# A change to a kernel

A Trainium2 kernel in raw Bass. Each change is traced through the code before it is run; then its result is given, and at the end why.

## The inputs

From the reference program:

~~~python
kernel_name = 'mk_gnn_resnorm_d2_gnn_r8_70e4b8'
~~~

The reference program's inputs, by name, type and shape:

~~~text
x: float32 [12500, 16]
src: int32 [400000]
dst: int32 [400000]
edge_type_8: int32 [400000]
L0_gnn_W1: float32 [8, 16, 16]
L0_gnn_root1: float32 [16, 16]
L0_gnn_b1: float32 [16]
L0_gnn_W2: float32 [8, 16, 16]
L0_gnn_root2: float32 [16, 16]
L0_gnn_b2: float32 [16]
L1_gnn_W1: float32 [64, 32]
L1_gnn_b1: float32 [64]
L1_gnn_W2: float32 [16, 64]
L1_gnn_b2: float32 [16]
~~~

## The kernel

This version passes the check below. Parts that the changes do not touch are left out, as marked.

~~~python
import numpy as np
import concourse.bass as bass
from concourse import mybir
from contextlib import ExitStack
P = 128
N, D, R, E = 12500, 16, 8, 400000
TG = 25
GE = P * TG
NG = E // GE
UNITS = [(0, 13), (13, 25)]
UMAX = 13
W = 128
NB = -(-N // P)
NP = NB * P
NW = NP // W
NACC = NP + W
CB = 7
CN = CB * P
# ... lines 19 to 24 stand in the diff
NCH = sum(len(c) for c in CHUNKS)
SPAN = 7
NBS = NB + SPAN - 1
QUADS = [(j, min(j + 4, TG)) for j in range(0, TG, 4)]
NQ = len(QUADS)
VSPLIT = 16
PER_TABLE = [[len(range(k, b - a, NT)) for k in range(NT)] for a, b in UNITS]
T_GROUP = [sum(p[k] for p in PER_TABLE) for k in range(NT)]
GR = 500 // TG
ROWS = -(-NG // GR)
assert GE * NG == E and NC * CB == NB and NG % 2 == 1
class Chain:
    def __init__(self, eng, sem):
        self.eng, self.sem, self.n = eng, sem, 0
    def do(self, ins):
        ins.then_inc(self.sem, 1)
        self.n += 1
    def wait(self, but=0):
        if self.n > but:
            self.eng.wait_ge(self.sem, self.n - but)
    def restart(self):
        if self.n:
            self.wait()
            self.eng.sem_clear(self.sem)
            self.n = 0
def each_group(eng, body, last=NG):
    with eng.Fori(0, last // 2) as h:
        for b in range(2):
            body(h * 2 + b, b, h)
    if last % 2:
        body(last - 1, 0, last // 2)
def build(nc, x, src, dst, et, l0w1, l0r1, l0b1, l0w2, l0r2, l0b2, l1w1, l1b1, l1w2, l1b2, out):
# ... lines 57 to 61 left out
    with ctx:
        def sb(name, shape, dt=f32):
            return ctx.enter_context(nc.sbuf_tensor(name, shape, dt))
        def sem(name):
            return ctx.enter_context(nc.semaphore(name))
        def sems(tag, names, pairs=""):
            s = {n: sem(f"{tag}_{n}") for n in names.split()}
            s.update({n: [sem(f"{tag}_{n}{k}") for k in range(2)] for n in pairs.split()})
            return s
        def carver(t):
            at = [0]
            def carve(*shape, dt=f32):
                size = int(np.prod(shape))
                words = size if dt != bf16 else -(-size // 2)
                v = t[:, at[0]:at[0] + words]
                at[0] += words
                assert at[0] <= t.shape[1], (at, t.shape)
                if dt != f32:
                    v = v.bitcast(dt)[:, 0:size]
                if len(shape) == 1:
                    return v
                names = "abcd"[:len(shape)]
# ... lines 84 to 90 stand in the diff
        src_i, dst_i, typ_i = (edges[:, k * NG * TG:(k + 1) * NG * TG].bitcast(i32).rearrange("p (g j) -> p g j", j=TG)
                               for k in range(3))
        fields = edges[:, 0:2 * NG * TG].bitcast(bf16).rearrange("p (g j f) -> p g j f", j=TG, f=4)
        LO, BLK, DST, TYP = range(4)
        src_s = edges[:, 2 * NG * TG:3 * NG * TG].bitcast(i32).rearrange("p (g j) -> p g j", j=TG)
        agg = sb("agg", [P, NACC])
        big = sb("big", [P, NACC])
        cnt = big[0:R, :]
        work = sb("work", [P, 6620])
        ident = sb("ident", [P, P])
        iota_w = sb("iota_w", [P, P])
        iota_r = sb("iota_r", [P, R])
        before = sb("before", [P, P])
# ... lines 104 to 109 stand in the diff
        dump = sb("dump", [P, 1])
        first_i = sb("first_i", [1, NG], i32)
        first_f = sb("first_f", [1, NG])
        base_tab = sb("base_tab", [P, NG + NW])
# ... lines 114 to 119 stand in the diff
        x_node = sb("x_node", [P, NB, D])
        wide_node = sb("wide_node", [P, NBS, D])
        h_node = wide_node[:, 0:NB, :]
        deg = sb("deg", [P, NB])
# ... lines 124 to 126 left out
        xs_c = sb("xs_c", [P, CB, D])
        xT_c = sb("xT_c", [ROW, CN])
        red = sb("red", [P, 2])
        red_all = sb("red_all", [P, 2])
# ... lines 131 to 137 stand in the diff
        typ_hot = carve(UMAX, R)
        rel = carve(UMAX)
        lo_hot = carve(TG, P, dt=bf16)
        blk_hot = carve(TG, NB, dt=bf16)
        es = [carve(3, TG, dt=i32) for _ in range(2)]
        lo_i, hi_i, rk_i = (carve(TG, dt=i32) for _ in range(3))
        neg, within, rank = (carve(TG) for _ in range(3))
# ... lines 145 to 153 left out
        carve = carver(big)
# ... lines 155 to 160 left out
        g_hid = [carve(4 * P) for _ in range(2)]
        msum = [carve(UMAX, D) for _ in range(2)]
        idx_o = [carve(UMAX, dt=i32) for _ in range(2)]
        idx_s = [carve(UMAX, dt=i32) for _ in range(2)]
# ... lines 165 to 189 stand in the diff
        ps_E = [bank[3], bank[4]]
        ps_xT = [bank[5], bank[6]]
        ps_o = bank[7]
# ... lines 193 to 200 stand in the diff
            sem(n) for n in "s_red s_redall s_flag s_tick s_vch s_ach".split())
# ... lines 202 to 218 stand in the diff
            return ap.rearrange("(b p) d -> p b d", p=P)
        @block.sync
        def _(sp):
            loads = []
            def load(o, i):
                sp.dma_start(o, i, allow_slow_non_contiguous=True).then_inc(s_loaded, 16)
                loads.append(1)
            sp.dma_start(first_i[0:1, :], dst.rearrange("(o g e) -> o g e", o=1, e=GE)[:, :, 0],
                         allow_slow_non_contiguous=True).then_inc(s_first, 16)
# ... lines 228 to 231 left out
            for k, (w, r, b) in enumerate(((l0w1, l0r1, l0b1), (l0w2, l0r2, l0b2))):
                load(wrel[k][:, :], w.rearrange("r d f -> (r d) f"))
                load(root[k][0:D, :], r)
                load(root[k][D:ROW, :], b.rearrange("(o f) -> o f", o=1))
            w1T = l1w1.rearrange("h k -> k h")
# ... lines 237 to 248 stand in the diff
                    sp.dma_start(o, i.rearrange(groups, p=P, j=TG)).then_inc(s_orig[n], 16)
            sp.wait_ge(s_flag, 1)
            fast = sp.value_load(flag_i[0:1, 0:1], min_val=0, max_val=1)
            with sp.If(fast == 1):
# ... lines 253 to 259 left out
                sp.dma_start(block_table[:, 0:TG], row_i.rearrange("p (g j) -> p g j", j=TG)).then_inc(so["blk"], 16)
# ... lines 261 to 263 left out
            sp.dma_start(blocks(h_table), h_node).then_inc(s_htab, 16)
            sp.wait_ge(s_flag, 2)
            fast2 = sp.value_load(flag_i[0:1, 1:2], min_val=0, max_val=1)
            with sp.If(fast2 == 1):
                sp.sem_inc(s_tick, 1)
# ... lines 269 to 284 stand in the diff
                    sp.dma_start(tab[k].rearrange("p (b d) -> p b d", d=D), blocks(sums[k][0:NP, :])).then_inc(s_sums, 16)
            sp.wait_ge(s_out, 1)
            sp.dma_start(blocks(out[0:(NB - 1) * P, :]), x_node[:, 0:NB - 1, :]).then_inc(s_out, 16)
            sp.dma_start(out[(NB - 1) * P:N, :], x_node[0:N - (NB - 1) * P, NB - 1, :]).then_inc(s_out, 16)
            sp.wait_ge(s_out, 33)
        LOADED = 16 * NLOAD
        @block.gpsimd
        def _(pool):
# ... lines 293 to 308 left out
            def gather(to, table, at):
                return pool.indirect_dma_start(out=to, out_offset=None, in_=table,
                                               in_offset=bass.IndirectOffsetOnAxis(ap=at, axis=0))
            def rows_general(s, table):
                with pool.Fori(0, NG) as g:
                    for u, (a, b) in enumerate(UNITS):
                        pool.wait_ge(s["xfree"][u], g + 1)
                        pool.sem_inc(s_tick, 1)
                        nc.gpsimd.tensor_copy(idx[u][:, 0:b - a], src_i[:, g, a:b]).then_inc(s["idx"], 1)
                        pool.wait_ge(s["idx"], 2 * g + (u + 1))
# ... lines 319 to 325 stand in the diff
                    if indices is None:
                        pool.wait_ge(s["es"][b], 48 * h + 48)
                        pool.sem_inc(s_tick, 1)
                    at = es[b][:, 0, :] if indices is None else indices[:, g, :]
                    nc.gpsimd.tensor_copy(idx[b][:, :], at).then_inc(s["idx"], 1)
# ... lines 331 to 341 stand in the diff
                rows_general(gen[0], x)
            pool.wait_ge(s_flag, 2)
# ... lines 344 to 352 stand in the diff
                pool.wait_ge(s_xtab, 32)
                def gather_unit(u, g):
                    a, b = UNITS[u]
                    pool.wait_ge(gs["xfree"][u], g + 1)
                    pool.sem_inc(s_tick, 1)
                    nc.gpsimd.tensor_copy(idx_s[u], src_i[:, g, a:a + b - a] if b - a == UMAX else src_i[:, g, a - 1:b]
                                          ).then_inc(gs["idx"], 1)
                    nc.gpsimd.tensor_copy(idx_d[u], dst_i[:, g, a:b] if b - a == UMAX else dst_i[:, g, a - 1:b]
                                          ).then_inc(gs["idx"], 1)
                    pool.wait_ge(gs["idx"], 4 * g + (2 * u + 2))
# ... lines 363 to 370 stand in the diff
                    pool.sem_inc(s_tick, 1)
                    pool.wait_ge(gs["idxo"], 2 * g + (u + 1))
                    pool.sem_inc(s_tick, 1)
                    for j in range(b - a):
                        k = j % NT
                        if j >= NT:
                            done = (PER_TABLE[0][k] if u else 0) + j // NT
                            pool.wait_ge(s_table[k], 16 * T_GROUP[k] * g + 16 * done)
                            pool.sem_inc(s_tick, 1)
# ... lines 380 to 394 left out
                for u in range(2):
                    scatter_unit(u, NG - 1)
                    scattered(u, NG - 1)
                pool.sem_inc(s_end, 1)
        @block.vector
# ... lines 400 to 405 stand in the diff
            dve.sem_inc(s_zeroed, 1)
            dve.wait_ge(s_iota, 7)
            band = node_buf[0:R, 0:P]
            ch.do(V.tensor_scalar(before[:, :], ident[:, :], 0.0, None, ALU.is_lt))
# ... lines 410 to 414 left out
            ch.do(V.tensor_scalar(expand[:, :], expand[:, :], 0.0, None, ALU.is_ge))
            dve.wait_ge(s_first, 16)
            ch.do(V.tensor_copy(first_f[0:1, :], first_i[0:1, :]))
            ch.wait()
# ... lines 419 to 435 stand in the diff
            off = work[:, 0:part]
            def flag(k, greatest, extra=None):
# ... lines 438 to 458 left out
            def one_hot(o, values, n, width, grid):
                return V.tensor_tensor(o, values.unsqueeze(2).to_broadcast([P, n, width]),
                                       grid.unsqueeze(1).to_broadcast([P, n, width]), ALU.is_equal)
# ... lines 462 to 464 left out
            def drain(base, count, s_acc, rows, counts):
                dve.wait_ge(s_acc, count)
                acc = agg[0:rows, bass.ds(base, W)]
                ch.do(V.tensor_tensor(acc, acc, ps_acc[0:rows, 0:W], ALU.add))
                if counts:
                    acc = cnt[:, bass.ds(base, W)]
                    ch.do(V.tensor_tensor(acc, acc, ps_cnt[0:R, 0:W], ALU.add))
# ... lines 472 to 502 left out
            def relational_and_sort():
                def group(g, b, h):
                    half = h
# ... lines 506 to 522 left out
                    base = dve.value_load(first_i[0:1, bass.ds(g, 1)], min_val=0, max_val=N - 1)
# ... lines 524 to 565 left out
                dve.sem_inc(so["rows"], 1)
# ... lines 567 to 579 left out
            def relational_sorted():
                def group(g, b, h):
                    base = dve.value_load(first_i[0:1, bass.ds(g, 1)], min_val=0, max_val=N - 1)
# ... lines 583 to 592 left out
            def nodes(phase):
                with dve.Fori(0, NC) as i:
# ... lines 595 to 599 left out
                    half = CN // 2
                    for h in range(2):
                        last = V.tensor_tensor(agg_c[:, h * half:(h + 1) * half], agg[:, bass.ds(i * CN + h * half, half)],
# ... lines 603 to 617 left out
            def wide(s):
                return s[:, :].unsqueeze(2).to_broadcast(full)
# ... lines 620 to 658 left out
            def reflections(n, v, xu, mu, t1, t2, t3, small, q):
# ... lines 660 to 708 left out
            def sheaf_unit(u, a, n, g, done):
# ... lines 710 to 731 left out
                v, xu, mu = g_vv[:, 0:n], g_xw[:, 0:n], g_msg[u][:, 0:n]
                xs = xx[u][:, 0:n, :].rearrange("p n (s r) -> p n s r", s=2)
                V.tensor_tensor(v.rearrange("p n s d -> p n (s d)"),
                                ps_v[:, 0:n * 2 * D].rearrange("p (n d) -> p n d", d=2 * D),
                                b_out[:, :].unsqueeze(1).to_broadcast([P, n, 2 * D]), ALU.add).then_inc(gs["vfree"], 1)
                dve.wait_ge(gs["gat"][u], g * (32 * n) + 32 * n)
                V.tensor_tensor(xu, xs[:, :, :, 0:D], xs[:, :, :, D:ROW].to_broadcast([P, n, 2, D]),
                                ALU.mult).then_inc(gs["xfree"][u], 1)
                dve.wait_ge(gs["xfree"][u], g + 2)
                reflections(n, v, xu, mu, g_m1[:, 0:n], g_m2[:, 0:n], g_m3[:, 0:n], g_small, g_qv[:, 0:n])
                ch.wait()
# ... lines 743 to 797 stand in the diff
            with dve.If(fast == 1):
                relational_and_sort()
# ... lines 800 to 805 left out
            dve.sem_inc(s_nodes, 1)
# ... lines 807 to 839 left out
        def _(act):
            A = nc.scalar
            ch = Chain(act, s_ach)
            def one_hot(o, negated, done):
                for j in range(TG):
                    ch.do(A.activation(o[:, j, :], iota_w[:, :], ACT.Square, bias=negated[:, j:j + 1]))
                ch.wait()
                A.activation(o, o, ACT.Relu, bias=1.0, scale=-1.0).then_inc(done, 1)
# ... lines 848 to 870 left out
            for phase in range(2):
                node = (x_node, wide_node)[phase]
# ... lines 873 to 875 left out
                with act.Fori(0, NC) as i:
# ... lines 877 to 881 left out
                    A.copy(xT_c[0:D, 4 * P:CN], ps_xT[1][0:D, 0:CN - 4 * P]).then_inc(s_xTc, 1)
            tmp = agg[:, 0:NB * D].rearrange("p (b d) -> p b d", d=D)
            act.wait_ge(s_exp, 1)
            A.activation(tmp, h_node, ACT.Exp).then_inc(s_act, 1)
            A.activation(deg[:, :], deg[:, :], ACT.Sqrt).then_inc(s_act, 1)
            act.wait_ge(s_exp, 2)
            A.activation(stat[1][:, :], stat[1][:, :], ACT.Ln).then_inc(s_act, 1)
            act.wait_ge(s_exp, 3)
            A.activation(stat[1][:, :], stat[1][:, :], ACT.Sqrt).then_inc(s_act, 1)
# ... lines 891 to 929 stand in the diff
                    for u, (a, b) in enumerate(UNITS):
                        nch = len(CHUNKS[u])
                        for s in range(nch + 1):
                            if s < nch:
                                m = (CHUNKS[u][s][1] - CHUNKS[u][s][0]) * P
                                act.wait_ge(gs["tr"], NCH * g + (done + s + 1))
                                A.copy(g_xT[s % 2][0:2 * ROW, 0:m], ps_t[s % 2][0:2 * ROW, 0:m]).then_inc(gs["xt"], 1)
                            if s > 0:
# ... lines 938 to 942 left out
                                A.activation(g_hid[c % 2][:, 0:m], ps_h[c % 2][:, 0:m], ACT.Relu,
                                             bias=b_hid[:, 0:1]).then_inc(gs["hs"], 1)
# ... lines 945 to 953 left out
        def _(pe):
            mm = nc.tensor.matmul
            def wait(s, value):
                pe.wait_ge(s, value)
                pe.sem_inc(s_tick, 1)
# ... lines 959 to 1040 left out
            def hidden_layers(tiles, s, rows, xT, hid, at, n0, n_all, v_at, v_wait):
                nch = len(tiles)
                for k in range(nch + 2):
                    if k < nch:
                        ca, cb = tiles[k]
                        for j in range(ca, cb):
                            last = nc.tensor.transpose(ps_t[k % 2][0:2 * ROW, (j - ca) * P:(j - ca + 1) * P],
                                                       rows[:, j, :], ident[:, :])
                        last.then_inc(s[at], 1)
                    if 0 < k <= nch:
                        c = k - 1
                        m = (tiles[c][1] - tiles[c][0]) * P
                        wait(s["xt"], n_all + (n0 + c + 1))
                        mm(ps_h[c % 2][:, 0:m], w_hid[:, :], xT[c % 2][0:2 * ROW, 0:m],
                           start=True, stop=True).then_inc(s["hp"], 1)
                    if k > 1:
                        c = k - 2
                        ca, cb = tiles[c]
                        wait(s["hs"], n_all + (n0 + c + 1))
                        if c == 0:
                            wait(s["vfree"], v_wait)
                        for j in range(ca, cb):
                            last = mm(v_at(j), hid[c % 2][:, (j - ca) * P:(j - ca + 1) * P], w_out[:, :], start=True, stop=True)
                        last.then_inc(s["vd"], 1)
            def sheaf_general():
                with pe.Fori(0, NG) as g:
                    done = 0
                    for u, (a, b) in enumerate(UNITS):
# ... lines 1069 to 1079 left out
                        wait(gs["msg"], 2 * g + (u + 1))
# ... lines 1081 to 1084 left out
                        with pe.Fori(0, NW) as w:
                            wait(gs["hot"], g * (2 * NW) + w + (u * NW + 1))
                            for j in range(n):
                                last = mm(ps_acc[0:D, 0:W], g_msg[u][:, j, 1, :], dst_hot[:, j, :], start=j == 0, stop=j == n - 1)
# ... lines 1089 to 1136 stand in the diff
            with pe.Else():
                relational_general(0)
            wait(s_nodes, 1)
# ... lines 1140 to 1173 left out
~~~

## The check

Each version is built for the chip and then run in the instruction-level simulator with its race detector on. The run must end, and the outputs must be finite and agree with the reference within bounds. A version can fail by a data race, a semaphore race, a deadlock, NaN or inf, wrong values, a read of memory that it has not written, or a refusal by the build. The simulator fills memory that was never written with NaN and refuses most reads of bytes that still belong to an earlier tile. The race detector takes semaphore waits and drains, with what follows from them, as order. Queue order serves between TensorE's matmuls and transposes, except in the row-tile case below; on another engine it does not order a compute instruction's write after an earlier compute instruction's read, whatever the distance. It also counts as data races, when nothing orders them, two engines on one PSUM bank and 32-partition quadrant, reads included; two matmuls from different row tiles of one tiling mode into one bank and quadrant; and two Pool instructions in which different Q7 cores both read or both write the same 16 partitions, the cores being counted from each operand's start partition. A wait on an engine's compute instruction covers its earlier compute instructions. Most reads of SBUF or PSUM bytes last written under another tensor's name are refused, padding included.

## Change 1, to the kernel above

~~~diff
--- before.py
+++ after.py
@@ -19,6 +19,9 @@
 NC = NB // CB
 HID = 64
 ROW = D + 1
+XS = 2 * D
+XY = XS + D
+XROW = XY + 3 * D // 2
 NT = 5
 TROWS = NP + P
 CHUNKS = [[(0, 4), (4, 8), (8, 12), (12, 13)], [(0, 4), (4, 8), (8, 12)]]
@@ -84,7 +87,9 @@
                 return v.rearrange(f"p ({' '.join(names)}) -> p {' '.join(names)}", **dict(zip(names, shape)))
             return carve
         h_table = nc.dram_tensor("h_table", [NP, D], f32).ap()
-        x1_table = nc.dram_tensor("x1_table", [TROWS, ROW], f32).ap()
+        x1_table = nc.dram_tensor("x1_table", [NP, XY], f32).ap()
+        win_table = nc.dram_tensor("win_table", [TROWS, XROW], f32).ap()
+        x1_plain = nc.dram_tensor("x1_plain", [NP, ROW], f32).ap()
         sums = [nc.dram_tensor(f"sums{k}", [TROWS, D], f32).ap() for k in range(NT)]
         block_table = nc.dram_tensor("block_table", [NG, 32], i32).ap()
         edges = sb("edges", [P, 3 * NG * TG])
@@ -104,6 +109,7 @@
         after = sb("after", [P, P])
         after_b = sb("after_b", [P, P], bf16)
         ones_b = sb("ones_b", [P, P], bf16)
+        ident_b = sb("ident_b", [P, P], bf16)
         earlier = sb("earlier", [P, TG, TG])
         expand = sb("expand", [R, P])
         ones = sb("ones", [P, P])
@@ -114,6 +120,8 @@
         wrel = [sb(f"wrel{k}", [P, D]) for k in range(2)]
         root = [sb(f"root{k}", [ROW, D]) for k in range(2)]
         w_hid = sb("w_hid", [2 * ROW, 2 * HID])
+        w_split = [sb(f"w_split{k}", [P, 2 * HID], bf16) for k in range(2)]
+        part_of = sb("part_of", [P, 4])
         b_hid = sb("b_hid", [2 * HID, 1])
         w_out = sb("w_out", [2 * HID, 2 * D])
         b_out = sb("b_out", [P, 2 * D])
@@ -131,7 +139,8 @@
         flag_f = sb("flag_f", [1, 2])
         flag_i = sb("flag_i", [1, 2], i32)
         idx = [sb(f"idx{b}", [P, TG], i32) for b in range(2)]
-        xx = [sb(f"xx{b}", [P, TG, 2 * ROW]) for b in range(2)]
+        xx_both = sb("xx_both", [P, 2 * TG * 2 * ROW])
+        xx = [xx_both[:, b * TG * 2 * ROW:(b + 1) * TG * 2 * ROW].rearrange("p (j r) -> p j r", r=2 * ROW) for b in range(2)]
         carve = carver(work)
         typ_x = carve(UMAX, R, D)
         dst_hot = carve(UMAX, W)
@@ -165,25 +174,35 @@
         idx_d = [carve(UMAX, dt=i32) for _ in range(2)]
         same, same_b = (carve(UMAX, P) for _ in range(2))
         tab = [big[:, k * NB * D:(k + 1) * NB * D] for k in range(NT)]
+        node_rows = big[:, 0:NB * XROW].rearrange("p (b f) -> p b f", f=XROW)
+        rest = big[:, NB * XROW:NB * (XROW + D)].rearrange("p (b d) -> p b d", d=D)
         carve = carver(big)
-        hot = [carve(TG, W) for _ in range(2)]
+        hot = [carve(TG, W, dt=bf16) for _ in range(2)]
         src_hot = carve(TG, P)
         msg_blk = carve(TG, SPAN, D)
         f_m1, f_m2 = (msg_blk.rearrange("p j s d -> p (j s d)")[:, k * TG * 2 * D:(k + 1) * TG * 2 * D].rearrange(
             "p (j s d) -> p j s d", s=2, d=D) for k in range(2))
+        w_four = big[:, 0:2 * HID]
+        w_rest = big[:, 2 * HID:4 * HID]
+        w_part = [big[:, (4 + k) * HID:(5 + k) * HID].bitcast(bf16) for k in range(3)]
         carve = carver(work)
-        f_vv, f_xw = (carve(TG, 2, D) for _ in range(2))
-        f_dT, f_xT, f_hid = ([carve(4 * P) for _ in range(2)] for _ in range(3))
+        f_vv = carve(TG, 2, D)
+        f_dT, f_xT = ([carve(4 * P, dt=bf16) for _ in range(2)] for _ in range(2))
+        f_hid = [carve(4 * P) for _ in range(2)]
         acc_odd = carve(NBS, D)
-        acc_src = [wide_node, acc_odd]
+        rows = [xx_both[:, 0:TG * (XY + D)].rearrange("p (j f) -> p j f", f=XY + D), carve(TG, XY + D)]
+        acc_w = carve(D)
+        msg_rest = carve(TG, D)
+        acc_src = [wide_node[:, :, :], acc_odd]
         carve = carver(node_buf)
         f_msg = carve(TG, 2, D)
         f_m3 = carve(TG, D)
         f_small = [carve(TG, 2) for _ in range(6)]
         f_qv = carve(TG)
         blk7 = [carve(TG, SPAN) for _ in range(2)]
-        f_neg = [carve(TG) for _ in range(2)]
-        xwin = [carve(ROW) for _ in range(2)]
+        f_neg = carve(TG)
+        xwin = [carve(XROW) for _ in range(2)]
+        msg_part = carve(TG, 3, D, dt=bf16)
         bank = [ctx.enter_context(nc.psum_tensor(f"bank{k}", [P, 512], f32)) for k in range(8)]
         ps_acc, ps_cnt, ps_hist = bank[0], bank[1], bank[2]
         ps_rank, ps_tot, ps_fld = bank[3], bank[4], bank[5]
@@ -193,8 +212,9 @@
         ps_t = [bank[1], bank[2]]
         ps_h = [bank[3], bank[4]]
         ps_v, ps_r, ps_s = bank[5], bank[6], bank[7]
-        ps_vv = [bank[5], bank[6]]
-        ps_x = bank[7]
+        ps_dT, ps_rT, ps_hid, ps_vv, ps_y = bank[1], bank[2], bank[3], [bank[4], bank[5]], bank[6]
+        ps_accw, ps_accT = bank[0][:, 0:D], bank[0][0:D, D:D + W]
+        ps_sum = [bank[7], ps_hid]
         s_iota, s_consts, s_zeroed, s_loaded, s_dst, s_first, s_row = (
             sem(n) for n in "s_iota s_consts s_zeroed s_loaded s_dst s_first s_row".split())
         s_red, s_redall, s_flag, s_tick, s_vch, s_ach = (
@@ -202,17 +222,17 @@
         s_orig = [sem(f"s_orig{k}") for k in range(2)]
         s_inv, s_E, s_aggc, s_xsc, s_xTp, s_xTc, s_node, s_hnode = (
             sem(n) for n in "s_inv s_E s_aggc s_xsc s_xTp s_xTc s_node s_hnode".split())
-        s_nodes, s_htab, s_ztab, s_xtab, s_exp, s_act, s_end, s_free, s_sums, s_out = (
-            sem(n) for n in "s_nodes s_htab s_ztab s_xtab s_exp s_act s_end s_free s_sums s_out".split())
+        s_nodes, s_htab, s_ztab, s_rows, s_xtab, s_exp, s_act, s_end, s_free, s_sums, s_out = (
+            sem(n) for n in "s_nodes s_htab s_ztab s_rows s_xtab s_exp s_act s_end s_free s_sums s_out".split())
         gen = [sems(f"gen{k}", "idx hot acc hhot hist", "xfree gat") for k in range(2)]
         so = sems("sort", "idx part hot acc nlo lohot hist blkhot tot totc base nrl rlhot fld fldps fldc rows rowsps blk",
                   "es esfree xfree gat")
         fa = sems("rel2", "idx part hot acc", "xfree gat")
         gs = sems("sheafg", "idx hot acc tr xt hp hs vd vfree rr rused same msg sp ms idxo", "xfree gat scat")
         s_table = [sem(f"s_table{k}") for k in range(NT)]
-        sh = sems("sheaf", "idx hot acc tr dt xd xdc ttr xt hp hs vd vfree neg srchot msg msgblk sc drained",
+        sh = sems("sheaf", "idx hot tr dt xd xdc ttr xt hp hs vd vfree neg srchot msg msgblk acc accc accT sc drained",
                   "xfree gat win winfree")
-        NLOAD = 24
+        NLOAD = 40
         block = ctx.enter_context(nc.Block())
         groups = "(g p j) -> p g j"
         def blocks(ap):
@@ -237,12 +257,16 @@
             for half, (a, b) in enumerate(((0, ROW), (ROW, 0))):
                 load(w_hid[a:a + D, half * HID:(half + 1) * HID], w1T[0:D, :])
                 load(w_hid[b:b + D, half * HID:(half + 1) * HID], w1T[D:2 * D, :])
+                for k in range(4):
+                    for end, i in enumerate((half, 1 - half)):
+                        load(w_four[end * 4 * D + k * D:end * 4 * D + (k + 1) * D, half * HID:(half + 1) * HID],
+                             w1T[i * D:(i + 1) * D, :])
                 load(b_hid[half * HID:(half + 1) * HID, :], l1b1.rearrange("(h o) -> h o", o=1))
                 load(w_out[half * HID:(half + 1) * HID, half * D:(half + 1) * D], l1w2.rearrange("d h -> h d"))
                 load(b_out[:, half * D:(half + 1) * D], l1b2.partition_broadcast(P))
             for k in range(NT):
                 load(sums[k].rearrange("(p f) d -> p (f d)", p=P), agg[:, 0:TROWS * D // P])
-            load(x1_table[NP:TROWS, :], agg[:, 0:ROW])
+            load(win_table[NP:TROWS, :], agg[:, 0:XROW])
             assert len(loads) == NLOAD, len(loads)
             def load_edges(n):
                 for k, (o, i) in enumerate(((src_i, src), (dst_i, dst), (typ_i, et))):
@@ -269,16 +293,19 @@
             with sp.Else():
                 load_edges(1)
             sp.wait_ge(s_ztab, 1)
-            sp.dma_start(blocks(x1_table[0:NP, :])[:, :, 0:D], x_node[:, :, :]).then_inc(s_xtab, 16)
-            sp.dma_start(blocks(x1_table[0:NP, :])[:, :, D], deg[:, :], allow_slow_non_contiguous=True).then_inc(s_xtab, 16)
             with sp.If(fast2 == 1):
+                sp.wait_ge(s_rows, 1)
+                sp.dma_start(blocks(x1_table), node_rows[:, :, 0:XY]).then_inc(s_xtab, 16)
+                sp.dma_start(blocks(win_table[0:NP, :]), node_rows).then_inc(s_xtab, 16)
                 sp.wait_ge(s_xtab, 32)
                 def window(g, b, h):
                     sp.wait_ge(sh["winfree"][b], h + 1)
                     base = sp.value_load(first_i[0:1, bass.ds(g, 1)], min_val=0, max_val=N - 1)
-                    sp.dma_start(xwin[b], x1_table[bass.ds(base, W), :]).then_inc(sh["win"][b], 16)
+                    sp.dma_start(xwin[b], win_table[bass.ds(base, W), :]).then_inc(sh["win"][b], 16)
                 each_group(sp, window)
             with sp.Else():
+                sp.dma_start(blocks(x1_plain)[:, :, 0:D], x_node[:, :, :]).then_inc(s_xtab, 16)
+                sp.dma_start(blocks(x1_plain)[:, :, D], deg[:, :], allow_slow_non_contiguous=True).then_inc(s_xtab, 16)
                 sp.wait_ge(s_end, 1)
                 sp.wait_ge(s_free, 1)
                 for k in range(NT):
@@ -319,7 +346,7 @@
                         pool.sem_inc(s_tick, 1)
                         for j in range(b - a):
                             gather(xx[u][:, j, 0:D], table, idx[u][:, j:j + 1]).then_inc(s["gat"][u], 16)
-            def rows_by_group(s, table, cols, indices):
+            def rows_by_group(s, table, cols, indices, to):
                 def group(g, b, h):
                     pool.wait_ge(s["xfree"][b], h + 1)
                     pool.sem_inc(s_tick, 1)
@@ -331,11 +358,11 @@
                     pool.wait_ge(s["idx"], g + 1)
                     pool.sem_inc(s_tick, 1)
                     for j in range(TG):
-                        gather(xx[b][:, j, 0:cols], table, idx[b][:, j:j + 1]).then_inc(s["gat"][b], 16)
+                        gather(to[b][:, j, 0:cols], table, idx[b][:, j:j + 1]).then_inc(s["gat"][b], 16)
                 each_group(pool, group)
             fast = pool.value_load(flag_i[0:1, 0:1], min_val=0, max_val=1)
             with pool.If(fast == 1):
-                rows_by_group(so, x, D, None)
+                rows_by_group(so, x, D, None, xx)
                 worst(2)
             with pool.Else():
                 pool.wait_ge(s_orig[0], 48)
@@ -344,9 +371,9 @@
             pool.wait_ge(s_htab, 16)
             fast2 = pool.value_load(flag_i[0:1, 1:2], min_val=0, max_val=1)
             with pool.If(fast2 == 1):
-                rows_by_group(fa, h_table, D, src_s)
+                rows_by_group(fa, h_table, D, src_s, xx)
                 pool.wait_ge(s_xtab, 32)
-                rows_by_group(sh, x1_table, ROW, src_s)
+                rows_by_group(sh, x1_table, XY, src_s, rows)
             with pool.Else():
                 pool.wait_ge(s_orig[1], 48)
                 rows_general(gen[1], h_table)
@@ -363,8 +390,8 @@
                     pool.sem_inc(s_tick, 1)
                     o = UMAX - (b - a)
                     for j in range(b - a):
-                        gather(xx[u][:, j, 0:ROW], x1_table, idx_s[u][:, o + j:o + j + 1]).then_inc(gs["gat"][u], 16)
-                        gather(xx[u][:, j, ROW:2 * ROW], x1_table, idx_d[u][:, o + j:o + j + 1]).then_inc(gs["gat"][u], 16)
+                        gather(xx[u][:, j, 0:ROW], x1_plain, idx_s[u][:, o + j:o + j + 1]).then_inc(gs["gat"][u], 16)
+                        gather(xx[u][:, j, ROW:2 * ROW], x1_plain, idx_d[u][:, o + j:o + j + 1]).then_inc(gs["gat"][u], 16)
                 def scatter_unit(u, g):
                     a, b = UNITS[u]
                     pool.wait_ge(gs["ms"], 2 * g + (u + 2))
@@ -400,6 +427,14 @@
         def _(dve):
             V = nc.vector
             ch = Chain(dve, s_vch)
+            def in_parts(v, parts, rest):
+                ch.do(V.tensor_copy(parts[0], v))
+                ch.wait()
+                ch.do(V.tensor_tensor(rest, v, parts[0], ALU.subtract))
+                ch.wait()
+                ch.do(V.tensor_copy(parts[1], rest))
+                ch.wait()
+                ch.do(V.tensor_tensor(parts[2], rest, parts[1], ALU.subtract))
             for t in (agg, big, x_node, w_hid, w_out, xT_c, ones, ones_b, deg):
                 ch.do(V.memset(t[:], 1.0 if t in (ones, ones_b, xT_c) else 0.0))
             ch.wait()
@@ -419,17 +454,41 @@
             ch.do(V.tensor_tensor(expand[:, :], expand[:, :], band, ALU.mult))
             ch.do(V.tensor_scalar(ident[:, :], ident[:, :], 0.0, None, ALU.is_equal))
             ch.wait()
+            ch.do(V.tensor_copy(ident_b[:, :], ident[:, :]))
+            ch.wait()
             for s in (gen[0], gen[1], so, fa, gs, sh):
                 for t in s["xfree"]:
                     dve.sem_inc(t, 1)
             for s in (s_node, gs["vd"], gs["vfree"], gs["rused"], gs["ms"], *gs["scat"], *so["esfree"],
-                      *sh["winfree"], sh["vd"], sh["vfree"], sh["sc"]):
+                      *sh["winfree"], sh["vfree"], sh["xdc"]):
                 dve.sem_inc(s, 1)
+            dve.sem_inc(sh["drained"], 2 * NQ)
             dve.sem_inc(s_consts, 1)
             dve.wait_ge(s_row, 1)
             ch.do(V.tensor_copy(base_tab[:, 0:NG], ps_acc[:, 0:NG]))
             dve.wait_ge(s_dst, 16)
             dve.wait_ge(s_loaded, LOADED)
+            in_parts(w_four, w_part, w_rest)
+            place, is_w3 = part_of[:, 0:1], part_of[:, 1:2]
+            ch.do(V.tensor_scalar(place, dump[:, 0:1], -float(NP), None, ALU.add))
+            ch.wait()
+            ch.do(V.tensor_scalar(part_of[:, 1:2], place, 3.0 * D, None, ALU.is_ge))
+            ch.do(V.tensor_scalar(part_of[:, 2:3], place, 4.0 * D, None, ALU.is_lt))
+            ch.do(V.tensor_scalar(part_of[:, 3:4], place, 7.0 * D, None, ALU.is_ge))
+            ch.wait()
+            ch.do(V.tensor_tensor(is_w3, is_w3, part_of[:, 2:3], ALU.mult))
+            ch.wait()
+            ch.do(V.tensor_tensor(is_w3, is_w3, part_of[:, 3:4], ALU.add))
+            ch.wait()
+            ch.do(V.tensor_scalar(part_of[:, 2:3], is_w3, -1.0, 1.0, ALU.mult, ALU.add))
+            ch.do(V.tensor_scalar(w_four, w_part[2], is_w3, None, ALU.mult))
+            ch.wait()
+            ch.do(V.tensor_scalar(w_rest, w_part[0], part_of[:, 2:3], None, ALU.mult))
+            ch.do(V.tensor_scalar(w_split[1][:, :], w_part[1], part_of[:, 2:3], None, ALU.mult))
+            ch.wait()
+            ch.do(V.tensor_tensor(w_split[0][:, :], w_rest, w_four, ALU.add))
+            ch.wait()
+            ch.do(V.memset(big[:, 0:8 * HID], 0.0))
             ch.wait()
             PART = 5
             part = NG // PART * TG
@@ -743,55 +802,76 @@
                 dve.sem_inc(gs["msg"], 1)
                 all_windows(u, g, gs, D, False)
             def sheaf_sorted():
+                parts = node_rows.bitcast(bf16)
+                scaled = node_rows[:, :, XS:XY]
+                ch.do(V.tensor_tensor(scaled, y, wide(deg), ALU.mult))
+                in_parts(y, [parts[:, :, k * D:(k + 1) * D] for k in range(3)], rest)
+                ch.wait()
+                ch.do(V.tensor_copy(parts[:, :, 3 * D:4 * D], parts[:, :, 0:D]))
+                in_parts(scaled, [parts[:, :, 2 * XY + k * D:2 * XY + (k + 1) * D] for k in range(3)], rest)
+                ch.wait()
+                dve.sem_inc(s_rows, 1)
                 ch.do(V.memset(wide_node[:, :, :], 0.0))
                 ch.do(V.memset(acc_odd, 0.0))
-                ch.wait()
-                def front(g, b, h):
-                    ch.do(V.tensor_scalar(f_neg[b], fields[:, g, :, LO], -1.0, None, ALU.mult))
+                ch.do(V.tensor_scalar(f_neg, fields[:, 0, :, LO], -1.0, None, ALU.mult))
+                ch.wait()
+                dve.sem_inc(sh["neg"], 1)
+                dve.wait_ge(s_xtab, 32)
+                def front(g, b):
                     ch.do(one_hot(blk7[b], fields[:, g, :, BLK], TG, SPAN, iota_w[:, 0:SPAN]))
                     one_hot(hot[b], fields[:, g, :, DST], TG, W, iota_w[:, :]).then_inc(sh["hot"], 1)
-                def back(g, b, h):
-                    _, regs = nc.values_load_multi_w_load_instructions(
-                        block_table[bass.ds(g, 1), 0:TG], engines=[mybir.EngineType.DVE], min_val=0, max_val=NB - 1,
-                        skip_runtime_bounds_check_because="a node's number shifted right by 7 is below NB")
-                    base = dve.value_load(first_i[0:1, bass.ds(g, 1)], min_val=0, max_val=N - 1)
-                    dve.wait_ge(sh["vd"], NQ * g + (NQ + 1))
+                def back(g, b, h, ahead=2):
+                    dve.wait_ge(sh["vd"], NQ * g + NQ)
                     v2 = f_vv.rearrange("p n s d -> p n (s d)")
                     for k, (a, c) in enumerate(((0, VSPLIT), (VSPLIT, TG))):
                         n = c - a
                         ch.do(V.tensor_tensor(v2[:, a:c, :], ps_vv[k][:, 0:n * 2 * D].rearrange("p (n d) -> p n d", d=2 * D),
                                               b_out[:, :].unsqueeze(1).to_broadcast([P, n, 2 * D]), ALU.add))
-                    xs = xx[b][:, :, :].rearrange("p n (s r) -> p n s r", s=2)
-                    ch.do(V.tensor_tensor(f_xw, xs[:, :, :, 0:D], xs[:, :, :, D:ROW].to_broadcast([P, TG, 2, D]), ALU.mult))
                     ch.wait()
                     dve.sem_inc(sh["vfree"], 1)
+                    dve.wait_ge(sh["xdc"], g + 2)
+                    xu = rows[b][:, :, XS:XY + D].rearrange("p n (s d) -> p n s d", s=2)
+                    reflections(TG, f_vv, xu, f_msg, f_m1, f_m2, f_m3, f_small, f_qv)
+                    ch.wait()
                     dve.sem_inc(sh["xfree"][b], 1)
-                    reflections(TG, f_vv, f_xw, f_msg, f_m1, f_m2, f_m3, f_small, f_qv)
+                    in_parts(f_msg[:, :, 1, :], [msg_part[:, :, k, :] for k in range(3)], msg_rest)
                     ch.wait()
                     dve.sem_inc(sh["msg"], 1)
                     V.tensor_tensor(msg_blk, blk7[b].unsqueeze(3).to_broadcast([P, TG, SPAN, D]),
                                     f_msg[:, :, 0, :].unsqueeze(2).to_broadcast([P, TG, SPAN, D]),
                                     ALU.mult).then_inc(sh["msgblk"], 1)
-                    drain(base, g + 1, sh["acc"], D, False)
+                    if ahead == 2:
+                        dve.wait_ge(sh["acc"], g + 1)
+                        dve.sem_inc(s_tick, 1)
+                        dve.wait_ge(sh["msgblk"], g + 1)
+                        dve.sem_inc(s_tick, 1)
+                        front(g + 2, b)
+                    _, regs = nc.values_load_multi_w_load_instructions(
+                        block_table[bass.ds(g, 1), 0:TG], engines=[mybir.EngineType.DVE], min_val=0, max_val=NB - 1,
+                        skip_runtime_bounds_check_because="a node's number shifted right by 7 is below NB")
+                    base = dve.value_load(first_i[0:1, bass.ds(g, 1)], min_val=0, max_val=N - 1)
+                    dve.wait_ge(sh["accT"], g + 1)
+                    acc = agg[0:D, bass.ds(base, W)]
+                    ch.do(V.tensor_tensor(acc, acc, ps_accT, ALU.add))
                     for q, (a, c) in enumerate(QUADS):
-                        dve.wait_ge(sh["sc"], NQ * g + (q + 2))
+                        dve.wait_ge(sh["sc"], NQ * g + (q + 1))
                         for j in range(a, c):
-                            acc = acc_src[j % 2].rearrange("p b d -> p (b d)") if j % 2 else \
-                                wide_node[:, :, :].rearrange("p b d -> p (b d)")
-                            acc = acc[:, bass.ds(regs[j] * D, SPAN * D)]
+                            acc = acc_src[j % 2].rearrange("p b d -> p (b d)")[:, bass.ds(regs[j] * D, SPAN * D)]
                             ch.wait(1)
-                            last = V.tensor_tensor(acc, acc, ps_h[q % 2][:, (j - a) * SPAN * D:(j - a + 1) * SPAN * D], ALU.add)
-                            ch.do(last)
+                            ch.do(V.tensor_tensor(acc, acc, ps_sum[q % 2][:, (j - a) * SPAN * D:(j - a + 1) * SPAN * D], ALU.add))
                         ch.wait()
                         dve.sem_inc(sh["drained"], 1)
+                    if ahead:
+                        ch.do(V.tensor_scalar(f_neg, fields[:, g + 1, :, LO], -1.0, None, ALU.mult))
+                        ch.wait()
+                        dve.sem_inc(sh["neg"], 1)
                     ch.restart()
-                front(0, 0, 0)
+                front(0, 0)
+                front(1, 1)
                 ch.restart()
-                def turn(g, b, h):
-                    front(g + 1, 1 - b, h + b)
-                    back(g, b, h)
-                each_group(dve, turn, NG - 1)
-                back(NG - 1, 0, NG // 2)
+                each_group(dve, back, NG - 2)
+                back(NG - 2, 1, NG // 2 - 1, ahead=1)
+                back(NG - 1, 0, NG // 2, ahead=0)
                 ch.do(V.tensor_tensor(wide_node[:, :, :], wide_node[:, :, :], acc_odd, ALU.add))
                 ch.restart()
             fast = dve.value_load(flag_i[0:1, 0:1], min_val=0, max_val=1)
@@ -891,39 +971,48 @@
             act.wait_ge(s_ztab, 1)
             fast2 = act.value_load(flag_i[0:1, 1:2], min_val=0, max_val=1)
             with act.If(fast2 == 1):
-                def front(g, b, h):
-                    for q, (a, c) in enumerate(QUADS):
-                        m = (c - a) * P
-                        act.wait_ge(sh["tr"], NQ * g + (q + 1))
-                        A.copy(f_dT[q % 2][:, 0:m], ps_t[q % 2][:, 0:m]).then_inc(sh["dt"], 1)
-                    act.wait_ge(sh["xd"], g + 1)
-                    A.copy(xx[b][:, :, ROW:2 * ROW], ps_x[:, 0:TG * ROW].rearrange("p (n r) -> p n r", r=ROW)).then_inc(sh["xdc"], 1)
-                    for s in range(NQ + 1):
-                        if s < NQ:
-                            m = (QUADS[s][1] - QUADS[s][0]) * P
-                            act.wait_ge(sh["ttr"], NQ * g + (s + 1))
-                            A.copy(f_xT[s % 2][0:2 * ROW, 0:m], ps_t[s % 2][0:2 * ROW, 0:m]).then_inc(sh["xt"], 1)
-                        if s > 0:
-                            c = s - 1
-                            m = (QUADS[c][1] - QUADS[c][0]) * P
-                            act.wait_ge(sh["hp"], NQ * g + (c + 1))
+                def squares(a, c):
+                    for j in range(a, c):
+                        ch.do(A.activation(src_hot[:, j, :], iota_w[:, :], ACT.Square, bias=f_neg[:, j:j + 1]))
+                def reduce(g):
+                    ch.wait()
+                    A.activation(src_hot, src_hot, ACT.Relu, bias=1.0, scale=-1.0).then_inc(sh["srchot"], 1)
+                    act.wait_ge(sh["acc"], g + 1)
+                    A.copy(acc_w, ps_accw).then_inc(sh["accc"], 1)
+                    ch.restart()
+                def rounds(g, b, before=None):
+                    if before is not None:
+                        act.wait_ge(sh["neg"], before + 1)
+                        act.sem_inc(s_tick, 1)
+                    for k in range(NQ + 2):
+                        if k < NQ:
+                            m = (QUADS[k][1] - QUADS[k][0]) * P
+                            act.wait_ge(sh["tr"], NQ * g + (k + 1))
+                            A.copy(f_dT[k % 2][:, 0:m], ps_dT[:, 0:m]).then_inc(sh["dt"], 1)
+                        if 0 < k <= NQ:
+                            m = (QUADS[k - 1][1] - QUADS[k - 1][0]) * P
+                            act.wait_ge(sh["ttr"], NQ * g + k)
+                            A.copy(f_xT[(k - 1) % 2][:, 0:m], ps_rT[:, 0:m]).then_inc(sh["xt"], 1)
+                        if k > 1:
+                            m = (QUADS[k - 2][1] - QUADS[k - 2][0]) * P
+                            act.wait_ge(sh["hp"], NQ * g + (k - 1))
                             act.sem_inc(s_tick, 1)
-                            act.wait_ge(sh["vd"], NQ * g + (max(c - 1, 0) + 1))
-                            A.activation(f_hid[c % 2][:, 0:m], ps_h[c % 2][:, 0:m], ACT.Relu,
-                                         bias=b_hid[:, 0:1]).then_inc(sh["hs"], 1)
-                def back(g, b, h):
-                    act.wait_ge(sh["hot"], g + 1)
-                    act.sem_inc(s_tick, 1)
-                    act.wait_ge(sh["sc"], NQ * g + 1)
-                    act.sem_inc(s_tick, 1)
-                    one_hot(src_hot, f_neg[b], sh["srchot"])
-                    ch.restart()
-                front(0, 0, 0)
+                            A.activation(f_hid[k % 2][:, 0:m], ps_hid[:, 0:m], ACT.Relu, bias=b_hid[:, 0:1]).then_inc(sh["hs"], 1)
+                        if k == NQ:
+                            act.wait_ge(sh["xd"], g + 1)
+                            A.copy(rows[b][:, :, XY:XY + D],
+                                   ps_y[:, 0:TG * D].rearrange("p (n d) -> p n d", d=D)).then_inc(sh["xdc"], 1)
+                        if before is not None and k < NQ:
+                            squares(*QUADS[k])
+                rounds(0, 0)
                 def turn(g, b, h):
-                    back(g, b, h)
-                    front(g + 1, 1 - b, h + b)
+                    rounds(g + 1, 1 - b, g)
+                    reduce(g)
                 each_group(act, turn, NG - 1)
-                back(NG - 1, 0, NG // 2)
+                act.wait_ge(sh["neg"], NG)
+                act.wait_ge(sh["sc"], NQ * (NG - 1))
+                squares(0, TG)
+                reduce(NG - 1)
             with act.Else():
                 with act.Fori(0, NG) as g:
                     done = 0
@@ -1089,48 +1178,86 @@
                             last.then_inc(gs["acc"], 1)
                         done += len(CHUNKS[u])
             def sheaf_sorted():
-                def front(g, b, h):
-                    wait(sh["hot"], g + 1)
-                    wait(sh["win"][b], 16 * h + 16)
-                    for q in range(NQ + 1):
-                        if q < NQ:
-                            a, c = QUADS[q]
-                            for j in range(a, c):
-                                last = nc.tensor.transpose(ps_t[q % 2][:, (j - a) * P:(j - a + 1) * P], hot[b][:, j, :], ident[:, :])
-                            last.then_inc(sh["tr"], 1)
-                        if q:
-                            a, c = QUADS[q - 1]
-                            wait(sh["dt"], NQ * g + q)
-                            for j in range(a, c):
-                                last = mm(ps_x[:, j * ROW:(j + 1) * ROW], f_dT[(q - 1) % 2][:, (j - a) * P:(j - a + 1) * P],
-                                          xwin[b], start=True, stop=True)
-                    last.then_inc(sh["xd"], 1)
-                    wait(sh["gat"][b], 16 * TG * h + 16 * TG)
-                    wait(sh["xdc"], g + 1)
-                    pe.sem_inc(sh["winfree"][b], 1)
-                    hidden_layers(QUADS, sh, xx[b], f_xT, f_hid, "ttr", 0, NQ * g,
-                                  lambda j: ps_vv[j // VSPLIT][:, (j % VSPLIT) * 2 * D:(j % VSPLIT + 1) * 2 * D], g + 1)
-                def back(g, b, h):
+                def acc(g, b):
                     wait(sh["msg"], g + 1)
                     for j in range(TG):
-                        last = mm(ps_acc[0:D, 0:W], f_msg[:, j, 1, :], hot[b][:, j, :], start=j == 0, stop=j == TG - 1)
+                        for k in range(3):
+                            last = mm(ps_accw, hot[b][:, j, :], msg_part[:, j, k, :],
+                                      start=j == 0 and k == 0, stop=j == TG - 1 and k == 2)
                     last.then_inc(sh["acc"], 1)
+                def rounds(g, b, h, between=None):
+                    for k in range(NQ + 3):
+                        if k:
+                            if k <= NQ:
+                                wait(sh["dt"], NQ * g + k)
+                        else:
+                            wait(sh["hot"], g + 1)
+                        if k < NQ:
+                            a, c = QUADS[k]
+                            for j in range(a, c):
+                                last = mm(ps_dT[:, (j - a) * P:(j - a + 1) * P], hot[b][:, j, :], ident_b[:, :], start=True, stop=True)
+                            last.then_inc(sh["tr"], 1)
+                        if k > 1 and k <= NQ + 1:
+                            wait(sh["xt"], NQ * g + (k - 1))
+                        if 0 < k <= NQ:
+                            a, c = QUADS[k - 1]
+                            dT = f_dT[(k - 1) % 2]
+                            parts = xwin[b].bitcast(bf16)
+                            if k == 1:
+                                wait(sh["win"][b], 16 * h + 16)
+                                wait(sh["gat"][b], 16 * TG * h + 16 * TG)
+                                wait(sh["xdc"], g + 1)
+                            for j in range(a, c):
+                                for i in range(3):
+                                    last = mm(ps_y[:, j * D:(j + 1) * D], dT[:, (j - a) * P:(j - a + 1) * P],
+                                              parts[:, 2 * XY + i * D:2 * XY + (i + 1) * D], start=i == 0, stop=i == 2)
+                            if k == NQ:
+                                last.then_inc(sh["xd"], 1)
+                            for j in range(a, c):
+                                mm(ps_rT[0:4 * D, (j - a) * P:(j - a + 1) * P], rows[b][:, j, 0:XS].bitcast(bf16), ident_b[:, :],
+                                   start=True, stop=True)
+                            mm(ps_rT[4 * D:8 * D, 0:(c - a) * P], parts[:, 0:4 * D], dT[:, 0:(c - a) * P],
+                               start=True, stop=True).then_inc(sh["ttr"], 1)
+                        if k > 2:
+                            wait(sh["hs"], NQ * g + (k - 2))
+                        if 1 < k <= NQ + 1:
+                            if k == 2:
+                                wait(sh["drained"], NQ * g + NQ // 2 * 2)
+                            m = (QUADS[k - 2][1] - QUADS[k - 2][0]) * P
+                            for i in range(2):
+                                last = mm(ps_hid[:, 0:m], w_split[i][:, :], f_xT[k % 2][:, 0:m], start=i == 0, stop=i == 1)
+                            last.then_inc(sh["hp"], 1)
+                        if k == NQ + 1:
+                            pe.sem_inc(sh["winfree"][b], 1)
+                        if k > 2:
+                            a, c = QUADS[k - 3]
+                            if k == 3:
+                                wait(sh["vfree"], g + 1)
+                            for j in range(a, c):
+                                o = ps_vv[j // VSPLIT][:, (j % VSPLIT) * 2 * D:(j % VSPLIT + 1) * 2 * D]
+                                last = mm(o, f_hid[(k - 3) % 2][:, (j - a) * P:(j - a + 1) * P], w_out[:, :], start=True, stop=True)
+                            last.then_inc(sh["vd"], 1)
+                        if k == NQ - 1 and between:
+                            between()
+                def back(g):
                     wait(sh["msgblk"], g + 1)
                     wait(sh["srchot"], g + 1)
                     for q, (a, c) in enumerate(QUADS):
-                        if q > 1:
-                            wait(sh["drained"], NQ * g + (q - 1))
+                        wait(sh["drained"], NQ * g + (2 * NQ + q - 1))
                         for j in range(a, c):
-                            last = mm(ps_h[q % 2][:, (j - a) * SPAN * D:(j - a + 1) * SPAN * D], src_hot[:, j, :],
+                            last = mm(ps_sum[q % 2][:, (j - a) * SPAN * D:(j - a + 1) * SPAN * D], src_hot[:, j, :],
                                       msg_blk[:, j, :, :].rearrange("p s d -> p (s d)"), start=True, stop=True)
                         last.then_inc(sh["sc"], 1)
-                    wait(sh["drained"], NQ * g + NQ)
-                front(0, 0, 0)
+                        if q == 1:
+                            wait(sh["accc"], g + 1)
+                            mm(ps_accT, acc_w, ident[:, :], start=True, stop=True).then_inc(sh["accT"], 1)
+                rounds(0, 0, 0)
                 def turn(g, b, h):
-                    front(g + 1, 1 - b, h + b)
-                    back(g, b, h)
+                    rounds(g + 1, 1 - b, h + b, lambda: acc(g, b))
+                    back(g)
                 each_group(pe, turn, NG - 1)
-                back(NG - 1, 0, NG // 2)
+                acc(NG - 1, 0)
+                back(NG - 1)
             fast = pe.value_load(flag_i[0:1, 0:1], min_val=0, max_val=1)
             with pe.If(fast == 1):
                 relational_and_sort()
~~~

### Trace

1. Hunks in order.
- Constants: XS=32, XY=48, XROW=72. Others: N=12500, NB=98, NP=12544, NG=125, TG=25, NQ=7.
- DRAM: `x1_table` [NP,48], `win_table` [12672,72], `x1_plain`.
- New SBUF tensors `ident_b`, `w_split`, `part_of`; `xx` becomes two views of `xx_both`.
- Re-carved `big`, `work`, `node_buf`; PSUM roles moved (accw/accT bank 0, dT 1, rT 2, hid 3, vv 4 and 5, y 6, sums 7 and 3).
- Semaphores `s_rows`, `accc`, `accT`; NLOAD 40.
- SP: weight loads and table stores. Pool: a `to` argument. DVE, ACT and PE: new `sheaf_sorted` pipelines.

2. Spaces. `work`: 800+1024+1024+1664+1600+16+400 = 6528 words, within 6620. `big`: `node_rows` 7056 plus `rest` 1568 = 8624; hot 3200 + src_hot 3200 + msg_blk 2800 = 9200; both within 12672. `rows[0]` takes 1600 of 1700 words. `node_buf` now needs 800+400+300+25+350+25+144+600 = 2644 words; its declaration is left out. New named tensors add under 1 KiB. Loads: 16 new (2 halves x 4 x 2), 24+16=40, which agrees.

3. Weights. Each `w_four` row block holds w1T block i, with i = half for the source end and 1-half for the destination end. That matches the old `w_hid` order. Does `in_parts` leave its last write exposed? The `ch.wait()` after `place` covers it before `w_four` is overwritten by `w_part[2]*is_w3`. With place = p (if `dump` is NP+p; its writer is left out), is_w3 marks rows 48–63 and 112–127. `w_split[0]` then has w part 0 on rows k=0..2 and part 2 on k=3; `w_split[1]` has part 1 on k=0..2 and zero on k=3. The data rows are y parts 1, 2, 3 and 1 again, so the products cover the split sum except w part 2 times y parts 2 and 3. `memset(big[:, 0:8 * HID], 0.0)` restores the zeros under `cnt`.

4. Node table. `parts` 0:48 get y's three parts, 48:64 the copy, f32 words 32:48 `scaled`, bf16 96:144 its parts. The second `in_parts` rewrites `rest` after a wait. SP stores after `s_rows`; DVE overwrites `big` with `hot` only after `s_xtab` 32. Can ACT write `src_hot` over `node_rows` earlier, since `neg` rises before that wait? Its first square comes in `rounds(1,1,0)` after `tr`, and PE's `tr` waits `hot`. Closed.

5. Operands. `hot^T @ ident_b`, `dT` with `parts`, and `rows` bitcast with `ident_b` are all bf16 pairs. Outputs are f32 PSUM of at most 512 columns; rT is written at partitions 0:64 and 64:128, which are column tiles sharing a row tile. The Trainium skill's PSUM page says `first_mm` clears a bank's bits, not its data. Each ps_y group of three is consecutive, so another column's finished sum survives. The 75-step accw group has no other bank-0 matmul inside it.

6. PE/ACT round k. PE: wait dt k, issue tr k+1, wait xt k-1, issue ttr k, wait hs k-2, issue hp k-1, then vd. ACT round k waits tr k+1, ttr k, hp k-1 and supplied dt k, xt k-1, hs k-2 in round k-1. First trip k=0, middle k=4 and tail agree: k=8 waits xt 7 and hs 6, k=9 waits hs 7. The cycle has no deadlock. `f_dT`, `f_xT` and `f_hid` slots are rewritten after the tr, ttr or hp that follows PE's read two quads earlier. The TensorE page says matmuls complete in program order.

7. Banks across groups. ps_y: PE at k=1 waits xdc g+1, with one initial increment, so group g-1 has been copied. ps_vv: vfree g+1 covers DVE's read of g-1. ps_hid doubles as `ps_sum[1]`: k=2 waits drained 7g+6 = 14+7(g-2)+6, exactly through q=5 of g-2, the last odd quad. `back` enters after hs 7, so ACT has finished the bank.

8. Quad parity. NQ is odd, so q=6 of g-1 and q=0 of g both use bank 7, while q=0 waits drained 7g+13, only through q=5 of g-1. Is that a collision? `back(g)` first does `wait(sh["msgblk"], g + 1)`, and DVE issues that product only after all drains of g-1 and `ch.restart()`. That closes it. q=2 waits 7g+15, q=0 of g drained.

9. Bank 0. accT waits accc, so ACT has left accw. DVE reads accT in back(g); PE's acc(g+1) waits msg g+2, after DVE's restart. `acc_w` is rewritten after acc g+1, later on PE than the previous accT. No collision.

10. DVE buffers. `front(g + 2, b)` overwrites `hot[b]` after acc g+1 and `blk7[b]` after msgblk g+1. f_m1 and f_m2 overlay `msg_blk`; DVE has waited every sc of g-1, hence PE's reads. `msg_part` is rewritten after accT of g-1. `f_neg` for g+1 is written after the sc of g, which followed srchot and thus ACT's squares. `src_hot` is squared after tr of g+1, later on PE than back(g-1).

11. Row and window buffers. Pool rewrites `rows[b]` after xfree, raised after vd (PE done) and reflections' `ch.wait()`. ACT's XY columns are written after xd, itself behind gat. `winfree` is a PE sequencer increment at k=8. Can it outrun reads of xwin? The xt wait at 7g+7 follows ttr of quad 6, the last such matmul. First use of `rows[0]` over `xx[1]` waits s_xtab, behind the node phase.

12. Turn progress and ends. At turn g, PE rounds(g+1) need hot g+2, from back(g-1), and acc(g) needs msg from back(g), which needs only rounds(g). DVE's acc wait is met at k=6; accT then needs reduce(g), after ACT's rounds(g+1). No cycle. The DVE loop covers g=0..122, the last making front(124,0); back(123) writes neg for 124, back(124) writes none. ACT's last wait is neg 125, the total. PE's slots are (g+1, 1-b, h+b): g=123 gives slot 0, h=62, as Pool and SP fill them.

13. Left out: `node_buf`'s size, `y`, and `reflections`, which now receives `xu` with n stride 64 instead of contiguous. Folding n and s together would not be possible on that view; the calls printed show nothing of the kind.

14. No printed line yields a fault. The riskiest access is bank 7 at the group boundary, closed by the msgblk wait. What remains is unseen space or view handling at build. The forecast is that the version passes.

Verdict before the run: it passes the check (chance of passing: 76 in 100).

### Result

The version passed the check.

## Why change 1 passed

A near version failed with a data race:

~~~text
PsumBankConflict: PSUM bank conflict (core 0): PE WRITE(bank0) and the earlier Activation READ(bank0) both use PSUM bank 0, partitions 0-31, and nothing orders them: the earlier instruction is Activation instruction #6909 and engine PE is only synchronized with Activation instructions through #6908.
Prior Instruction I-5808 : ACT TensorCopy wait:S[sheaf_acc]>=R[Activation_tmp_5707] out=[dt.float32@work_set+6112:[[6620, 128], [1, 16]]] in=[dt.float32@bank0_set:[[512, 128], [1, 16]]]  update:S[sheaf_accc]++1
[cut]
~~~

From that version to this one:

~~~diff
--- before.py
+++ after.py
@@ -29,6 +29,4 @@
 SPAN = 7
 NBS = NB + SPAN - 1
-HALVES = [0, 4, 7, 11, 14, 18, 21, TG]
-SUMMED = list(zip(HALVES, HALVES[1:]))
 QUADS = [(j, min(j + 4, TG)) for j in range(0, TG, 4)]
 NQ = len(QUADS)
@@ -217,5 +215,5 @@
         ps_dT, ps_rT, ps_hid, ps_vv, ps_y = bank[1], bank[2], bank[3], [bank[4], bank[5]], bank[6]
         ps_accw, ps_accT = bank[0][:, 0:D], bank[0][0:D, D:D + W]
-        ps_sum = [bank[7], bank[0][:, D + W:D + W + 3 * SPAN * D]]
+        ps_sum = [bank[7], ps_hid]
         s_iota, s_consts, s_zeroed, s_loaded, s_dst, s_first, s_row = (
             sem(n) for n in "s_iota s_consts s_zeroed s_loaded s_dst s_first s_row".split())
@@ -465,5 +463,5 @@
                       *sh["winfree"], sh["vfree"], sh["xdc"]):
                 dve.sem_inc(s, 1)
-            dve.sem_inc(sh["drained"], NQ)
+            dve.sem_inc(sh["drained"], 2 * NQ)
             dve.sem_inc(s_consts, 1)
             dve.wait_ge(s_row, 1)
@@ -856,5 +854,5 @@
                     acc = agg[0:D, bass.ds(base, W)]
                     ch.do(V.tensor_tensor(acc, acc, ps_accT, ALU.add))
-                    for q, (a, c) in enumerate(SUMMED):
+                    for q, (a, c) in enumerate(QUADS):
                         dve.wait_ge(sh["sc"], NQ * g + (q + 1))
                         for j in range(a, c):
@@ -1224,4 +1222,6 @@
                             wait(sh["hs"], NQ * g + (k - 2))
                         if 1 < k <= NQ + 1:
+                            if k == 2:
+                                wait(sh["drained"], NQ * g + NQ // 2 * 2)
                             m = (QUADS[k - 2][1] - QUADS[k - 2][0]) * P
                             for i in range(2):
@@ -1243,6 +1243,6 @@
                     wait(sh["msgblk"], g + 1)
                     wait(sh["srchot"], g + 1)
-                    for q, (a, c) in enumerate(SUMMED):
-                        wait(sh["drained"], NQ * g + (NQ + q - 1))
+                    for q, (a, c) in enumerate(QUADS):
+                        wait(sh["drained"], NQ * g + (2 * NQ + q - 1))
                         for j in range(a, c):
                             last = mm(ps_sum[q % 2][:, (j - a) * SPAN * D:(j - a + 1) * SPAN * D], src_hot[:, j, :],
~~~

The easiest place to break is bank 0 between two engines. `A.copy(acc_w, ps_accw).then_inc(sh["accc"], 1)` reads it on ACT, and it is issued after the Relu that raises `srchot`. PE's `wait(sh["srchot"], g + 1)` therefore does not cover the copy.

In this version the sums avoid the bank: `ps_sum = [bank[7], ps_hid]` uses banks 7 and 3. PE's next bank-0 write is `ps_accT`, directly behind `wait(sh["accc"], g + 1)`.

The near version put odd sums at bank 0 from column `D + W` = 144. The one at q=1 was issued before that wait; those at q=3 and q=5 come after it. The message names the copy (it waits `sheaf_acc`, updates `sheaf_accc`) as Activation #6909, with PE synchronized only through #6908, likely the Relu. PE's own instruction is cut from the message; by the printed order it is the q=1 sum, the only bank-0 write that PE issues between its `srchot` and `accc` waits. Copied columns 0 to 15 are disjoint from the sums, but the message counts the bank, and the Trainium skill's PSUM page says disjoint columns of one bank and quadrant still collide.

Moving to bank 3 makes a new hazard, hidden-layer matmuls against DVE drains. `wait(sh["drained"], NQ * g + NQ // 2 * 2)` closes it: 7g+6, less the initial 14, is through q=5 of group g-2. ACT's reads there end before PE passes the last `hs` wait.

The trace in hindsight. Steps 7 and 9 decide it: step 7 recounts the `drained` wait that lets the sums share `ps_hid`, and step 9 closes bank 0 with `accc`, the pair the near version broke. Step 8's boundary recounts as well: q=0 waits 7g+13, which is q=5 of g-1, and `msgblk` covers q=6. The final step ranks bank 7 as riskiest, while the near run failed on bank 0. Step 3 rested on the unseen writer of `dump`, step 2 on the unseen size of `node_buf`, and step 13 on unseen `y` and `reflections`. The pass settles these for the build and simulator only; a chip run is not run.

To carry over. When a PSUM output moves to another bank, list every engine that still reads that bank and find the wait covering its last read before the first new write; a wait on an earlier instruction of that engine does not cover a later one, and disjoint columns do not help.
